# A change to a kernel

A Trainium2 kernel in raw Bass. Each change is traced through the code before it is run; then its result is given, and at the end why.

## The inputs

From the reference program:

~~~python
kernel_name = 'mk_seq_preln_d2_jaxref_r8_393f93'
~~~

The reference program's inputs, by name, type and shape:

~~~text
L0_attn_x: float32 [16, 512, 128]
L0_attn_w_dw: float32 [128, 3]
L0_attn_w_pw: float32 [128, 128]
L0_attn_w_qkv: float32 [384, 128]
L0_attn_w_o: float32 [128, 128]
L0_attn_w_gate: float32 [128, 128]
L0_attn_b_gate: float32 [128]
L0_attn_ln_g: float32 [128]
L0_attn_ln_b: float32 [128]
L0_attn_w_moe_gate: float32 [4, 128]
L0_attn_w1: float32 [4, 512, 128]
L0_attn_b1: float32 [4, 512]
L0_attn_w2: float32 [4, 128, 512]
L0_attn_b2: float32 [4, 128]
L0_ffn_gate_w: float32 [8, 128]
L0_ffn_expert_w1: float32 [8, 128, 256]
L0_ffn_expert_w2: float32 [8, 256, 128]
L0_ffn_ln_gamma: float32 [128]
L0_ffn_ln_beta: float32 [128]
L1_attn_Wq: float32 [128, 128]
L1_attn_Wk: float32 [128, 128]
L1_attn_Wv: float32 [128, 128]
L1_ffn_wr: float32 [128, 8]
L1_ffn_br: float32 [8]
L1_ffn_w1: float32 [8, 128, 512]
L1_ffn_b1: float32 [8, 512]
L1_ffn_w2: float32 [8, 512, 128]
L1_ffn_b2: float32 [8, 128]
~~~

## The kernel

This version passes the check below. Parts that the changes do not touch are left out, as marked.

~~~python
from contextlib import ExitStack
from dataclasses import dataclass
import numpy as np
import concourse.bass as bass
from concourse import mybir
F32 = mybir.dt.float32
F32R = mybir.dt.float32r
BF16 = mybir.dt.bfloat16
I32 = mybir.dt.int32
U32 = mybir.dt.uint32
ALU = mybir.AluOpType
ACT = mybir.ActivationFunctionType
AX = mybir.AxisListType
P = 128
BATCHES = 16
SEQ = 512
CT = SEQ // P
TOKENS = BATCHES * SEQ
TILES = TOKENS // P
HEADS, HD = 16, 8
MOE = 4
MOE_CHUNKS = 512 // P
EXPERTS = 8
# ... lines 24 to 33 stand in the diff
ROWS = EXPERTS * REGION + SPARE
NO_TOKEN = 9000.0
@dataclass
class SimpleWhere:
    index: object
    row: object
# ... lines 40 to 44 left out
def _columns():
    at = 0
    for name, n in [("pw", P), ("q", P), ("k", P), ("v", P), ("o", P), ("gate", P),
# ... lines 48 to 56 left out
def _const_columns():
    at = 0
    for name, n in [("ident", P), ("cos", SEQ), ("sin", SEQ), ("tri", P), ("block", P),
                    ("heads", HEADS), ("before", P), ("ids", TILES), ("iota", EXPERTS),
                    ("region", EXPERTS), ("slots", NSLOT)]:
# ... lines 62 to 65 left out
def program(nc, x, xt, wsmall, consts, w1t, w2t, wr0, wr1, out):
    rows_dram = [nc.dram_tensor(f"rows{i}", (ROWS, ROW[i]), F32, kind="Internal").ap() for i in range(2)]
# ... lines 68 to 70 left out
    mid_dram = nc.dram_tensor("mid", (NSLOT * SLOT, P), F32, kind="Internal").ap()
    with ExitStack() as ctx:
        def sb(name, shape, dt=F32):
            return ctx.enter_context(nc.sbuf_tensor(name, shape, dt))
# ... lines 75 to 77 left out
        before = sb("before", [P, P], BF16)
# ... lines 79 to 82 left out
        slot_row = sb("slot_row", [P, NSLOT], I32)
        slot_expert = sb("slot_expert", [P, NSLOT], I32)
# ... lines 85 to 94 left out
        scattered = [[ctx.enter_context(nc.semaphore(f"scattered{layer}_{u}")) for u in range(RINGS[layer])] for layer in range(2)]
        stored = [[ctx.enter_context(nc.semaphore(f"stored{layer}_{u}")) for u in range(DEPTH)] for layer in range(2)]
        shared = dict(nc=nc, X=X, w=w, c=c, PS=PS, before=before, ones=ones,
                      minus_half=minus_half, eps=eps, scratch=scratch)
        slots = dict(slot_row=slot_row, slot_expert=slot_expert, where=where)
        with ExitStack() as front, ExitStack() as sems:
            H = front.enter_context(nc.sbuf_tensor("H", [P, TOKENS], F32))
# ... lines 102 to 105 left out
            mixture(sems=sems, H=H, LG=LG, raw1=raw1, w1_in=w1_in, gates_dram=gates_dram, w2t=w2t, rows=rows_dram[0], scattered=scattered[0], **slots, **shared)
        clear_semaphores(nc)
        with ExitStack() as sems:
            routed(0, sems=sems, rows=rows_dram[0], weights=wr0, dest=mid_dram, stored=stored[0], **slots, **shared)
            softmax_attention(sems=sems, mid=mid_dram, rows=rows_dram[1], scattered=scattered[1], **slots, **shared)
            routed(1, sems=sems, rows=rows_dram[1], weights=wr1, dest=out, stored=stored[1], **slots, **shared)
# ... lines 112 to 116 left out
def after_previous(eng, sem, b, per=1):
    if not (isinstance(b, int) and b == 0):
        eng.wait_ge(sem, b * per)
# ... lines 120 to 122 left out
def attention_front(nc, sems, X, w, c, PS, before, ones, minus_half, eps, scratch, H, LG, raw1, w1_in, w1t, wsmall, consts, W, C, x, xt, z_dram, den_dram):
    with ExitStack() as ctx:
        def sb(name, shape, dt=F32):
            return ctx.enter_context(nc.sbuf_tensor(name, shape, dt))
        def sem(name):
            return sems.enter_context(nc.semaphore("a_" + name))
# ... lines 129 to 169 left out
        weights_in = sem("weights_in"); consts_in = sem("consts_in"); made = sem("made")
# ... lines 171 to 207 left out
        def since(b, n):
            return not isinstance(b, int) or b >= n
# ... lines 210 to 224 left out
        def _(sp):
            def load(b):
                after_previous(sp, x_in, b, 16)
                src = x[bass.ds(b, 1), :, :].rearrange("o (c p) d -> p (o c) d", p=P)
                sp.dma_start(columns(H, b).rearrange("p (c d) -> p c d", c=CT), src).then_inc(x_in, 16)
                sp.dma_start(columns(XT, b), xt[:, bass.ds(b * SEQ, SEQ)]).then_inc(xt_in, 16)
            def stack(b, u, between):
                for which, (src, dst, signal) in enumerate([(qphi, qr, q_stacked), (kphi, kr, k_stacked)]):
# ... lines 233 to 235 left out
                    sp.wait_ge(phi_ready, 2 * b + which + 1)
# ... lines 237 to 252 left out
            sp.dma_start(C[:, :], consts).then_inc(consts_in, 16)
            load(1)
            stages(sp, steps)
            for q in range(MOE):
                sp.dma_start(raw1[:, q * SEQ:(q + 1) * SEQ], w1t[:, q * SEQ:(q + 1) * SEQ]).then_inc(w1_in[q], 16)
            sp.wait_ge(x_in, 16 * BATCHES)
# ... lines 259 to 333 left out
        def _(pe):
# ... lines 335 to 367 left out
            def scores(b, u, t, f):
# ... lines 369 to 379 left out
                for g in range(4):
                    for j in range(4):
                        rows, cols = slice(32 * j, 32 * j + HD), slice(t * P, (t + 1) * P)
# ... lines 383 to 394 left out
            def weigh(b, u, t):
                if t == 0:
                    after_previous(pe, attn_ready, b)
                else:
                    pe.wait_ge(state_ready, 3 * b + t)
                    nc.tensor.matmul(PS[:, 5, t * P:(t + 1) * P], state[:, t - 1, :],
                                     qphi[:, u, t * P:(t + 1) * P], start=True, stop=False, skip_group_check=True)
                for j in range(4):
                    if j == 3:
                        pe.wait_ge(last_ready, 4 * b + t + 1)
                    else:
                        pe.wait_ge(am_ready, 12 * b + 3 * t + j + 1)
                    for g in range(4):
                        mm = nc.tensor.matmul(PS[32 * g:32 * g + 32, 5, t * P:(t + 1) * P],
                                              vm[:, u, t, j, 32 * g:32 * g + 32],
                                              am[:, j, g * P:(g + 1) * P],
                                              start=(t == 0 and j == 0), stop=(j == 3), skip_group_check=True)
                    mm.then_inc(am_used, 1)
# ... lines 413 to 424 left out
            def gate(b, u):
                if since(b, 2):
                    pe.wait_ge(lg_ready, b + (-1))
                pe.wait_ge(denT_ready, b + 1)
                pe.wait_ge(delta_ready, b + 1)
                nc.tensor.matmul(PS[:, 7, :], w("gate"), delta[:, u, :], start=True, stop=True).then_inc(gate_psum, 1)
# ... lines 431 to 503 left out
        def _(act):
            act.dma_start(W[:, :], wsmall).then_inc(weights_in, 16)
# ... lines 506 to 555 left out
            def exps(b, n):
                act.wait_ge(rot_summed, 2 * b + n + 1)
                nc.scalar.activation(ex[:, n, :], rot[:, n, 0, :], ACT.Exp)
                nc.scalar.activation(rot[:, n, 1, :], rot[:, n, 0, :], ACT.Relu).then_inc(exp_ready, 1)
# ... lines 560 to 652 left out
        def _(dve):
# ... lines 654 to 707 left out
            def close(b):
                dve.wait_ge(wo_psum, b + 1)
                dve.wait_ge(th_ready, b + 1)
                after_previous(dve, x2_copied, b)
                nc.vector.scalar_tensor_tensor(x2T[:, :], th[:, :], 1.0, PS[:, 7, :], ALU.add, ALU.mult).then_inc(x2_step, 1)
                dve.wait_ge(x2_step, 2 * b + 1)
                dve.wait_ge(x1_copied, b + 1)
                nc.vector.tensor_tensor(x2T[:, :], x2T[:, :], x1c[:, :], ALU.add).then_inc(x2_step, 1)
# ... lines 716 to 728 left out
            def make_taps():
                dve.wait_ge(consts_in, 16)
                nc.vector.tensor_copy(before[:, :], c("before"))
                dve.wait_ge(weights_in, 16)
# ... lines 733 to 791 left out
def mixture(nc, sems, X, w, c, PS, before, ones, minus_half, eps, scratch, H, LG, raw1, w1_in, gates_dram, w2t, rows, slot_row, slot_expert, where, scattered):
    with ExitStack() as ctx:
        def sb(name, shape, dt=F32):
            return ctx.enter_context(nc.sbuf_tensor("m_" + name, shape, dt))
        def sem(name):
            return sems.enter_context(nc.semaphore("m_" + name))
# ... lines 798 to 802 left out
        gate = sb("gate", [P, MOE, TILES])
# ... lines 804 to 820 left out
        s_used = sem("s_used"); out_psum = sem("out_psum"); oe_ready = sem("oe_ready"); with_x = sem("with_x"); carried = sem("carried"); summed = sem("summed"); back_psum = sem("back_psum")
        x_ready = sem("x_ready")
# ... lines 823 to 825 left out
        routing = Routing(0, ctx, nc, sems, X, w, c, PS, before, ones, minus_half, eps, scratch, rows, slot_row, slot_expert, where,
# ... lines 827 to 842 left out
        def two_before(eng, sem, b, e):
            if e >= 2 or not isinstance(b, int) or b:
                eng.wait_ge(sem, MOE * b + (e - 1))
# ... lines 846 to 853 left out
        def wait_high(eng, b, n):
            e, k = divmod(n, MOE_CHUNKS)
            vector_so_far = len(ROUNDED) * e + sum(r <= k for r in ROUNDED)
            if by_vector(n):
                eng.wait_ge(rounded, MOE * len(ROUNDED) * b + vector_so_far)
            else:
                eng.wait_ge(sh_ready, (N - MOE * len(ROUNDED)) * b + n + 1 - vector_so_far)
        def wait_used(eng, b, n):
            e, k = divmod(n, MOE_CHUNKS)
            if k == MOE_CHUNKS - 1:
                eng.wait_ge(out_psum, MOE * b + e + 1)
            else:
                eng.wait_ge(s_used, (N - MOE) * b + e * (MOE_CHUNKS - 1) + k + 1)
        @block.sync
        def _(sp):
            for q in range(MOE):
                sp.dma_start(raw2[:, q * SEQ:(q + 1) * SEQ], w2t[:, q * SEQ:(q + 1) * SEQ]).then_inc(w2_in[q], 16)
            sp.wait_ge(gT_ready, 1)
            sp.dma_start(gates_dram.rearrange("(h e) t p -> (e t) h p", h=2), gT[:, :, :]).then_inc(gates_out, 16)
            sp.wait_ge(gates_out, 16)
            def one(b, v, p, r, tp, tr):
                if b is not None:
                    if isinstance(b, int) and b == 1:
                        sp.wait_ge(w_split, 2 * MOE)
                    if not isinstance(b, int) or b >= 2:
                        sp.wait_ge(oe_ready, MOE * (b + (-1)))
                    src = gates_dram[:, bass.ds(b * CT, CT), :].rearrange("e t p -> e (t p)").unsqueeze(0)
                    sp.dma_start(gb[v][:, :, :], src.to_broadcast([P, MOE, SEQ])).then_inc(gb_in[v], 16)
# ... lines 882 to 884 left out
        def _(pool):
            routing.pool_begin(pool)
            def sums(b, e, v):
                acc = oe[:, total_of(v), :]
                if e == 1:
                    pool.wait_ge(oe_ready, MOE * b + 1)
                    nc.gpsimd.tensor_tensor(carrier[:, :], minus_half[:, :], minus_half[:, :], ALU.mult).then_inc(carried, 1)
                    nc.gpsimd.tensor_tensor(acc, acc, XT[:, bass.ds(b * SEQ, SEQ)], ALU.add).then_inc(with_x, 1)
# ... lines 893 to 908 left out
        def _(pe):
# ... lines 910 to 924 left out
            def down(b, n):
                e, k = divmod(n, MOE_CHUNKS)
                bank = PS[:, 3 + e % 2, :]
                if k == 0:
                    two_before(pe, oe_ready, b, e)
                f = slice(n * P, (n + 1) * P)
                if first(b) and k == 0:
                    pe.wait_ge(w_split, 2 * e + 2)
                wait_high(pe, b, n)
                nc.tensor.matmul(bank, w2h[:, f], Sh[:, n % 4, :], start=(k == 0), stop=False)
                nc.tensor.matmul(bank, w2l[:, f], Sh[:, n % 4, :], start=False, stop=False)
                pe.wait_ge(sl_ready, N * b + n + 1)
                last = nc.tensor.matmul(bank, w2h[:, f], Sl[:, n % 4, :], start=False, stop=(k == MOE_CHUNKS - 1))
                if k == MOE_CHUNKS - 1:
                    last.then_inc(out_psum, 1)
                else:
                    last.then_inc(s_used, 1)
# ... lines 942 to 954 left out
            def one(b, v, p, r, tp, tr):
                for n in range(N):
# ... lines 957 to 960 left out
                    lagging = chunk(b, p, n, 3)
# ... lines 962 to 969 left out
        def _(act):
# ... lines 971 to 976 left out
            nc.scalar.activation(gate[:, :, :], gate[:, :, :], ACT.Exp).then_inc(exp_done, 1)
            high(raw2, w2h, w2_in, 0)
            nc.scalar.preload_act_table(ACT.Silu)
            def copy_back(p):
                act.wait_ge(back_psum, p + 1)
                nc.scalar.activation(X[:, bass.ds(p * CT, CT), :], PS[:, 7, :].rearrange("p (c d) -> p c d", c=CT),
                                     ACT.Copy).then_inc(x_ready, 1)
# ... lines 984 to 1015 left out
        def _(dve):
            def split_first(b, v):
                rows = H[:, bass.ds(b * SEQ, SEQ)]
                nc.vector.tensor_copy(HH[:, v, :], rows).then_inc(parts, 1)
            def split_second(b, v):
                rows = H[:, bass.ds(b * SEQ, SEQ)]
                dve.wait_ge(parts, 2 * b + 1)
                nc.vector.tensor_tensor(HL[:, v, :], rows, HH[:, v, :].bitcast(F32), ALU.subtract).then_inc(parts, 1)
# ... lines 1024 to 1032 left out
            nc.vector.tensor_tensor(gate[:, :, :], by_expert, wide(top[:, :]), ALU.subtract).then_inc(gate_step, 1)
# ... lines 1034 to 1037 left out
            nc.vector.tensor_reduce(total[:, :], gate[:, :, :].rearrange("p e t -> p t e"), AX.X, ALU.add).then_inc(gate_step, 1)
# ... lines 1039 to 1041 left out
            nc.vector.tensor_tensor(gate[:, :, :], gate[:, :, :], wide(top[:, :]), ALU.mult).then_inc(gates_ready, 1)
            low(raw2, w2h, w2l, 0, 1)
            routing.dve_begin(dve)
            def gated(b, e, v):
                dve.wait_ge(out_psum, MOE * b + e + 1)
                if e == 0:
                    dve.wait_ge(gb_in[v], 8 * (b + (2 - v)) if isinstance(b, int) else 8 * b + 8 * (2 - v))
                    if not isinstance(b, int) or b >= 2:
                        dve.wait_ge(back_psum, b + (-1))
                elif not isinstance(b, int) or b:
# ... lines 1052 to 1054 left out
            def one(b, v, p, r, tp, tr):
                for n in range(N):
                    if b is not None:
# ... lines 1058 to 1066 left out
                        if isinstance(b, int) and b == 0 and n % 2 == 1 and n < 12:
# ... lines 1068 to 1072 left out
                    more = b is not None and not (isinstance(b, int) and b == BATCHES - 1)
                    if n % 4 == 3:
                        lagging = chunk(b, p, n, 7)
                        if lagging:
                            gated(lagging[0], lagging[1] // 4, v if n >= 7 else 1 - v)
# ... lines 1078 to 1095 left out
class Routing:
    def __init__(self, layer, ctx, nc, sems, X, w, c, PS, before, ones, minus_half, eps, scratch, rows, slot_row, slot_expert, where,
                 bank, scattered, x_ready):
        self.layer, self.nc, self.X, self.c, self.before, self.ones = layer, nc, X, c, before, ones
        self.minus_half, self.eps, self.scratch, self.rows = minus_half, eps, scratch, rows
        self.slot_row, self.slot_expert, self.where, self.x_ready = slot_row, slot_expert, where, x_ready
        width = ROW[layer]
        self.buffers = buffers = len(scattered)
        self.router = w(f"router{layer}")
        self.bias = w("br1")
        self.bank = PS[:, bank, :]
        def sb(name, shape, dt=F32):
            return ctx.enter_context(nc.sbuf_tensor(f"r{layer}_" + name, shape, dt))
        def sem(name):
            return sems.enter_context(nc.semaphore(f"r{layer}_" + name))
# ... lines 1111 to 1114 left out
        self.row = sb("row", [P, buffers, CT, width])
# ... lines 1116 to 1121 left out
        self.hot32 = sb("hot32", [P, CT, EXPERTS])
        self.soft = sb("soft", [P, 3, CT, EXPERTS])
        self.small = sb("small", [P, 4, CT])
        self.shift = sb("shift", [P, CT])
        self.base = sb("base", [P, EXPERTS])
# ... lines 1127 to 1133 stand in the diff
        self.ends = sb("ends", [P, EXPERTS])
        self.jump = sb("jump", [P, EXPERTS])
        self.slot_at = sb("slot_at", [P, NSLOT])
        self.number = sb("number", [P, NSLOT])
        self.skipped = sb("skipped", [P, NSLOT])
        self.over = sb("over", [P, EXPERTS, NSLOT])
        self.passed = sb("passed", [P, NSLOT, EXPERTS])
# ... lines 1141 to 1166 left out
        self.padded = sem("padded")
        self.table = sem("table")
    def dve_begin(self, dve):
        nc = self.nc
        nc.vector.tensor_copy(self.base[:, :], self.c("region")).then_inc(self.place_step, 1)
        if not self.layer:
            nc.vector.memset(self.where.index[:, :], 0)
        nc.vector.memset(self.row[:, :, :, P:ROW[self.layer]], 0.0).then_inc(self.place_step, 1)
        dve.wait_ge(self.place_step, 2)
    def dve_statistics(self, dve, b, u, turn):
        nc = self.nc
        wait_apart(dve, nc, self.x_ready, b + 1, self.scratch)
        for t in range(CT):
            xt = self.X[:, bass.ds(b * CT + t, 1), :].rearrange("p o d -> p (o d)")
# ... lines 1181 to 1185 left out
    def dve_normalise(self, dve, b, u, turn):
        nc = self.nc
        dve.wait_ge(self.rstd_ready, b + 1)
        if not isinstance(turn, int) or turn:
            dve.wait_ge(self.scattered[u], 16 * CT * turn)
        for t in range(CT):
            xt = self.X[:, bass.ds(b * CT + t, 1), :].rearrange("p o d -> p (o d)")
# ... lines 1193 to 1200 left out
    def dve_largest(self, dve, b, u, turn):
# ... lines 1202 to 1206 left out
        if self.layer:
# ... lines 1208 to 1217 left out
        if not self.layer:
# ... lines 1219 to 1221 left out
    def dve_pick(self, dve, b, u, turn):
# ... lines 1223 to 1225 left out
        if self.layer:
# ... lines 1227 to 1269 left out
    def dve_end(self, dve):
# ... lines 1271 to 1273 left out
        nc.vector.tensor_scalar(self.slot_at[:, :], self.c("slots"), float(SLOT), None, ALU.mult).then_inc(table, 1)
# ... lines 1275 to 1284 left out
        nc.vector.tensor_scalar(self.jump[:, :], self.tiles[:, :], -float(SLOT), float(REGION), ALU.mult, ALU.add).then_inc(table, 1)
# ... lines 1286 to 1292 left out
        nc.vector.tensor_scalar(self.slot_expert[:, :], self.number[:, :], float(EXPERTS - 1), None, ALU.min).then_inc(table, 1)
# ... lines 1294 to 1300 left out
    def pool_begin(self, pool):
        nc = self.nc
        nc.gpsimd.memset(self.padding[:, :, :], 0.0).then_inc(self.ve_done, 1)
        pool.wait_ge(self.ve_done, 1)
        if self.layer:
            nc.gpsimd.memset(self.padding[:, :, COL_ID:COL_ID + 1], NO_TOKEN).then_inc(self.cleared, 1)
# ... lines 1307 to 1309 left out
    def pool_inverse_deviation(self, pool, b, u, turn):
# ... lines 1311 to 1314 left out
        if self.layer:
            after_previous(pool, self.xn_ready, b)
        nc.gpsimd.tensor_tensor(self.rstd[:, :], self.ve[:, :], self.minus_half[:, :], ALU.pow).then_inc(self.rstd_ready, 1)
    def pool_scatter(self, pool, b, u, turn):
        nc = self.nc
        if not self.layer:
            pool.wait_ge(self.tv_ready, b + 1)
        pool.wait_ge(self.pos_ready, b + 1)
        if self.layer:
# ... lines 1324 to 1326 left out
        for t in range(CT):
            nc.gpsimd.indirect_dma_start(
                out=self.rows, out_offset=bass.IndirectOffsetOnAxis(ap=self.posi[:, u, t:t + 1], axis=0),
# ... lines 1330 to 1334 left out
    def act_normalise(self, act, b, u, turn):
        nc = self.nc
        act.wait_ge(self.shift_ready, b + 1)
        if not isinstance(turn, int) or turn:
            act.wait_ge(self.scattered[u], 16 * CT * turn)
        nc.scalar.activation(self.row[:, u, :, COL_ID:COL_ID + 1], self.c("ids")[:, bass.ds(b * CT, CT)].unsqueeze(2), ACT.Copy)
        for t in range(CT):
            xt = self.X[:, bass.ds(b * CT + t, 1), :].rearrange("p o d -> p (o d)")
# ... lines 1343 to 1385 left out
        act.wait_ge(self.soft_ready, b + 1)
        self.nc.scalar.activation(self.soft[:, 1, :, :], self.soft[:, 0, :, :], ACT.Silu)
        self.nc.scalar.activation(self.soft[:, 2, :, :], self.soft[:, 0, :, :], ACT.Silu, scale=-1.0).then_inc(self.exp_ready, 1)
    def act_copy_x(self, act, b, u, turn):
        nc = self.nc
# ... lines 1391 to 1405 stand in the diff
    chunks = (2, 4)[layer]
    B1 = 2 * chunks * P
    B2 = B1 + chunks
    with ExitStack() as ctx:
        def sb(name, shape, dt=F32):
            return ctx.enter_context(nc.sbuf_tensor(f"f{layer}_" + name, shape, dt))
        def sem(name):
            return sems.enter_context(nc.semaphore(f"f{layer}_" + name))
        row = sb("row", [P, DEPTH, 2, ROW[layer]])
        wt = sb("wt", [P, DEPTH, weights.shape[2]])
        xT = sb("xT", [P, 2, SLOT])
        hid = sb("hid", [P, 2, chunks, SLOT])
# ... lines 1418 to 1424 left out
        res = sb("res", [P, DEPTH, 2, P])
        token = sb("token", [P, DEPTH, 2], I32)
        told = sb("told", [P, CT])
        rows_in = [sem(f"rows_in{u}") for u in range(DEPTH)]
        weights_in = [sem(f"weights_in{u}") for u in range(DEPTH)]
        xT_psum = sem("xT_psum"); xT_ready = sem("xT_ready"); h_psum = sem("h_psum")
        hid_ready = sem("hid_ready"); out_psum = sem("out_psum"); y_ready = sem("y_ready"); stats = sem("stats")
        mv_ready = sem("mv_ready"); ve_done = sem("ve_done"); rstd_ready = sem("rstd_ready")
        xb_ready = sem("xb_ready"); centred_ready = sem("centred_ready")
        found = sem("found"); res_ready = sem("res_ready"); told_done = sem("told_done")
        block = ctx.enter_context(nc.Block(no_gpsimd_drain=True))
        ident = c("ident")
        def over_slots(eng, step):
# ... lines 1438 to 1448 stand in the diff
            return isinstance(s, int) and s == NSLOT - 1
# ... lines 1450 to 1461 stand in the diff
                             res[:, u:u + 2, :, :]).then_inc(stored[u + 1], 16)
            if layer:
                over_slots(sp, lambda s, u, turn: load(s, u))
            else:
                for s in range(NSLOT):
# ... lines 1467 to 1476 stand in the diff
                pool.wait_ge(mv_ready, s + 1)
                nc.gpsimd.tensor_tensor(ve[:, v, :], mv[:, v, :, 1], eps[:, 0:2], ALU.add).then_inc(ve_done, 1)
                pool.wait_ge(ve_done, s + 1)
                nc.gpsimd.tensor_tensor(rstd[:, v, :], ve[:, v, :], minus_half[:, 0:2], ALU.pow).then_inc(rstd_ready, 1)
            def store(s, u):
                pool.wait_ge(res_ready, s + 1)
                after_previous(pool, told_done, s)
                nc.gpsimd.tensor_tensor(told[:, :], minus_half[:, :], minus_half[:, :], ALU.mult).then_inc(told_done, 1)
                for a in range(2):
                    nc.gpsimd.indirect_dma_start(
                        out=dest, out_offset=bass.IndirectOffsetOnAxis(ap=token[:, u, a:a + 1], axis=0),
                        in_=res[:, u, a, :], in_offset=None, bounds_check=TOKENS - 1, oob_is_err=False).then_inc(stored[u], 16)
            def step(s, u, turn):
                if layer:
                    store(s, u)
                    return
                inverse_deviation(s, u % 2)
# ... lines 1494 to 1500 stand in the diff
                pe.wait_ge(rows_in[u], 16 * (turn + 1))
                for a in range(2):
                    mm = nc.tensor.transpose(PS[:, u % 2, a * P:(a + 1) * P], row[:, u, a, 0:P], ident)
                mm.then_inc(xT_psum, 1)
            def up(s, u, turn):
                pe.wait_ge(weights_in[u], 16 * (turn + 1))
                pe.wait_ge(xT_ready, s + 1)
                for f in range(chunks):
                    bank, half = divmod(f, 2)
                    mm = nc.tensor.matmul(PS[:, 2 + 2 * (u % 2) + bank, half * SLOT:(half + 1) * SLOT],
                                          wt[:, u, f * P:(f + 1) * P], xT[:, u % 2, :], start=True, stop=True)
                mm.then_inc(h_psum, 1)
            def down(s, u):
                pe.wait_ge(hid_ready, s + 1)
                if since(s, 2):
                    pe.wait_ge(res_ready if layer else y_ready, s - 1)
                v = u % 2
                for a in range(2):
                    for f in range(chunks):
                        mm = nc.tensor.matmul(PS[:, 6 + v, a * P:(a + 1) * P], hid[:, v, f, a * P:(a + 1) * P],
                                              wt[:, u, (chunks + f) * P:(chunks + f + 1) * P],
                                              start=(f == 0), stop=(f == chunks - 1))
                mm.then_inc(out_psum, 1)
            turn_rows(0, 0, 0)
            def step(s, u, turn):
                if not last(s):
                    turn_rows(s + 1, (u + 1) % DEPTH, turn + (u + 1) // DEPTH)
                up(s, u, turn)
# ... lines 1529 to 1537 stand in the diff
                nc.scalar.activation(xT[:, v, :], PS[:, v, 0:SLOT], ACT.Copy).then_inc(xT_ready, 1)
            def gelu(s, u):
                act.wait_ge(h_psum, s + 1)
                if since(s, 2):
                    act.wait_ge(out_psum, s - 1)
                v = u % 2
                if layer:
                    for f in range(chunks):
                        bank, half = divmod(f, 2)
                        ins = nc.scalar.activation(hid[:, v, f, :], PS[:, 2 + 2 * v + bank, half * SLOT:(half + 1) * SLOT],
                                                   ACT.Gelu, bias=wt[:, u, B1 + f:B1 + f + 1])
# ... lines 1549 to 1551 left out
            def gate(s, u, turn):
                act.wait_ge(out_psum, s + 1)
                if since(s, 2):
                    act.wait_ge(centred_ready, s - 1)
                v = u % 2
                for a in range(2):
                    ins = nc.scalar.activation(y[:, v, a, :], PS[:, 6 + v, a * P:(a + 1) * P], ACT.Copy,
                                               scale=row[:, u, a, COL_TV:COL_TV + 1])
                ins.then_inc(y_ready, 1)
            copy_xT(0, 0)
            def step(s, u, turn):
                if not last(s):
                    copy_xT(s + 1, (u + 1) % 2)
# ... lines 1565 to 1573 stand in the diff
                dve.wait_ge(rows_in[u], 16 * (turn + 1))
                if since(s, DEPTH):
                    dve.wait_ge(stored[u], 32 * turn)
                nc.vector.tensor_copy(token[:, u, :].unsqueeze(2), row[:, u, :, COL_ID:COL_ID + 1])
            def add_x(s, u, turn):
                v = u % 2
                dve.wait_ge(weights_in[u], 16 * (turn + 1))
                if since(s, 2):
                    dve.wait_ge(res_ready, s - 1)
                nc.vector.tensor_tensor(xb[:, v, :, :], row[:, u, :, COL_X:COL_X + P],
                                        wt[:, u, B2:B2 + P].unsqueeze(1).to_broadcast([P, 2, P]), ALU.add).then_inc(xb_ready, 1)
                dve.wait_ge(xb_ready, s + 1)
                dve.wait_ge(out_psum, s + 1)
                nc.vector.tensor_tensor(res[:, u, :, :], PS[:, 6 + v, 0:SLOT].rearrange("p (a d) -> p a d", a=2),
                                        xb[:, v, :, :], ALU.add).then_inc(res_ready, 1)
# ... lines 1589 to 1601 left out
            def statistics(s, u):
                v = u % 2
                if since(s, 2):
                    dve.wait_ge(res_ready, s - 1)
# ... lines 1606 to 1612 left out
            def close(s, u, turn):
                v = u % 2
                if since(s, DEPTH):
                    dve.wait_ge(stored[u | 1], 16 * turn)
                dve.wait_ge(mv_ready, s + 1)
                for a in range(2):
                    ins = nc.vector.scalar_tensor_tensor(centred[:, v, a, :], y[:, v, a, :], mv[:, v, a, 0:1], w("gamma"),
                                                         ALU.subtract, ALU.mult)
                ins.then_inc(centred_ready, 1)
                dve.wait_ge(centred_ready, s + 1)
                dve.wait_ge(rstd_ready, s + 1)
                for a in range(2):
                    ins = nc.vector.scalar_tensor_tensor(res[:, u, a, :], centred[:, v, a, :], rstd[:, v, a:a + 1],
                                                         w("beta"), ALU.mult, ALU.add)
                ins.then_inc(res_ready, 1)
            def step(s, u, turn):
                if layer:
                    take_token(s, u, turn)
                    add_x(s, u, turn)
                    return
                statistics(s, u)
                if since(s, 1):
                    close(s + (-1), (u - 1) % DEPTH, turn - (u == 0))
            if not layer:
# ... lines 1637 to 1643 stand in the diff
            return ctx.enter_context(nc.sbuf_tensor("s_" + name, shape, dt))
        def sem(name):
            return sems.enter_context(nc.semaphore("s_" + name))
        qk = sb("qk", [P, P])
        st = sb("st", [P, CT, 6])
# ... lines 1649 to 1671 left out
        pT_psum = sem("pT_psum"); pT_ready = sem("pT_ready"); out_psum = sem("out_psum")
        inv_done = sem("inv_done"); x_ready = sem("x_ready")
        block = ctx.enter_context(nc.Block(no_gpsimd_drain=True))
        ident = c("ident")
        routing = Routing(1, ctx, nc, sems, X, w, c, PS, before, ones, minus_half, eps, scratch, rows, slot_row, slot_expert, where,
                          bank=7, scattered=scattered, x_ready=x_ready)
# ... lines 1678 to 1681 left out
        def over_steps(eng, step):
            for b in range(STEPS[0], LOOP[0]):
                step(b, b % 2, b % 4, (b - 2) // 4)
            with eng.Fori(0, (LOOP[1] - LOOP[0]) // 4) as i:
                for k in range(4):
                    step(i * 4 + (LOOP[0] + k), (LOOP[0] + k) % 2, (LOOP[0] + k) % 4, i + 1)
            for b in range(LOOP[1], STEPS[1]):
                step(b, b % 2, b % 4, (b - 2) // 4)
        def exists(b):
            return not isinstance(b, int) or 0 <= b < BATCHES
        def tile(b, t, lag):
            b, t = (b, t - lag) if t >= lag else (b + (-1), t - lag + CT)
            return (b, t) if exists(b) else None
        def not_first(b, t, n):
            return not isinstance(b, int) or CT * b + t >= n
        @block.sync
        def _(sp):
            routing.sp_padding(sp)
        @block.gpsimd
        def _(pool):
            def inverse_deviations(b):
                parts = slice(0 if exists(b + 2) else 1, 2 if exists(b + (-1)) else 1)
                shape = [P, parts.stop - parts.start, CT]
                if exists(b + 2):
                    pool.wait_ge(ln_stats, b + 3)
                    if not isinstance(b, int) or b >= -1:
                        pool.wait_ge(xn_ready, b + 2)
                if exists(b + (-1)):
                    pool.wait_ge(routing.ln_stats, b)
                    if not isinstance(b, int) or b >= 2:
# ... lines 1712 to 1717 left out
            def fetch(b, u):
                if not isinstance(b, int) or b >= 2:
                    pool.wait_ge(added, b + (-1))
                nc.gpsimd.tensor_copy(where_now[:, u, :], where.index[:, bass.ds(b * CT, CT)]).then_inc(located, 1)
                pool.wait_ge(located, b + 1)
                nc.gpsimd.tensor_tensor(told[:, :], minus_half[:, :], minus_half[:, :], ALU.mult).then_inc(told_done, 1)
                for t in range(CT):
                    nc.gpsimd.indirect_dma_start(
                        out=G[:, u, t, :], out_offset=None, in_=mid,
                        in_offset=bass.IndirectOffsetOnAxis(ap=where_now[:, u, t:t + 1], axis=0)).then_inc(fetched[u], 16)
            def step(b, u, ring, turn):
                if exists(b + 3):
                    fetch(b + 3, 1 - u)
                ending = isinstance(b, int) and b == BATCHES
                if ending:
                    inverse_deviations(b)
                if exists(b + (-3)):
                    routing.pool_scatter(pool, b + (-3), (ring - 3) % 4, None)
                if (exists(b + 2) or exists(b + (-1))) and not ending:
                    inverse_deviations(b)
            routing.pool_begin(pool)
            over_steps(pool, step)
            routing.pool_end(pool)
        @block.tensor
        def _(pe):
# ... lines 1743 to 1773 left out
            def weigh(b, u, t):
                pe.wait_ge(pT_ready, CT * b + t + 1)
                if t == 0:
                    pe.wait_ge(v_ready, b + 1)
                    if not_first(b, 0, 2 * CT):
                        pe.wait_ge(x_ready, b + (-1))
                for m in range(CT):
                    mm = nc.tensor.matmul(PS[:, OUT[u], t * P:(t + 1) * P], probT[:, t % 2, m * P:(m + 1) * P], v[:, u, m, :],
                                          start=(m == 0), stop=(m == CT - 1))
                mm.then_inc(out_psum, 1)
            def step(b, u, ring, turn):
# ... lines 1785 to 1793 stand in the diff
                    if t == 1 and exists(b + 1):
                        turn_xn(b + 1)
                    if t == 2 and exists(b + (-2)):
# ... lines 1797 to 1802 stand in the diff
                        project(b + 1, 1 - u)
                    if t == 3 and exists(b + 1):
                        values(b + 1, 1 - u)
            over_steps(pe, step)
        @block.scalar
        def _(act):
# ... lines 1809 to 1818 left out
            def exps(b, u, t):
                act.wait_ge(max_ready, CT * b + t + 1)
                if not_first(b, t, 2):
                    act.wait_ge(pT_psum, CT * b + (t - 1))
                if t == 0 and not_first(b, 0, 2 * CT):
                    act.wait_ge(inv_done, b + (-1))
                nc.scalar.activation(prob[:, t % 2, :], PS[:, 2 + t % 2, :], ACT.Exp, bias=nmax[:, t:t + 1],
                                     accum_out=total[:, u, t:t + 1]).then_inc(prob_ready, 1)
            def copy_p(b, t):
                act.wait_ge(pT_psum, CT * b + t + 1)
                if not_first(b, t, 2):
                    act.wait_ge(out_psum, CT * b + (t - 1))
# ... lines 1831 to 1841 stand in the diff
                        copy_x(b + 1, 1 - u)
                    if t == 2 and exists(b + (-2)):
                        routing.act_copy_xT(act, b + (-2), u, None)
                    if t == 2 and exists(b + 1):
                        copy_y(b + 1, 1 - u)
                    if t == 3 and exists(b + (-2)):
                        routing.act_copy_x(act, b + (-2), (ring - 2) % 4, None)
                    if t == 3 and exists(b + 1):
                        copy_v(b + 1, 1 - u)
            over_steps(act, step)
            routing.pad(act, range(EXPERTS // 2, EXPERTS))
        @block.vector
        def _(dve):
            dve.wait_ge(qk_psum, 1)
            nc.vector.tensor_copy(qk[:, :], PS[:, 1, 0:P]).then_inc(qk_ready, 1)
            def stats(b, u):
                dve.wait_ge(fetched[u], 8 * CT * b + 8 * CT * (2 - u))
                xb = X[:, bass.ds(b * CT, CT), :]
                nc.vector.tensor_tensor(xb, xb, G[:, u, :, :], ALU.add).then_inc(added, 1)
                wait_apart(dve, nc, added, b + 1, apart[:, 0:1])
                for t in range(CT):
                    nc.vector.bn_stats(st[:, t, :], X[:, bass.ds(b * CT + t, 1), :].rearrange("p o d -> p (o d)")).then_inc(ln, 1)
# ... lines 1864 to 1867 left out
            def normalise(b):
                dve.wait_ge(rstd_ready, b + 1)
                after_previous(dve, xT_psum, b)
                for t in range(CT):
                    xt = X[:, bass.ds(b * CT + t, 1), :].rearrange("p o d -> p (o d)")
# ... lines 1873 to 1879 left out
            def residual(b, u):
# ... lines 1881 to 1883 left out
                dve.wait_ge(out_psum, CT * b + CT)
                for t in range(CT):
                    xt = X[:, bass.ds(b * CT + t, 1), :].rearrange("p o d -> p (o d)")
                    ins = nc.vector.scalar_tensor_tensor(xt, PS[:, OUT[u], t * P:(t + 1) * P], inverse[:, t:t + 1], xt,
                                                         ALU.mult, ALU.add)
                ins.then_inc(x_ready, 1)
            def step(b, u, ring, turn):
                for t in range(CT):
                    if exists(b):
                        largest(b, t)
                    if t == 0 and exists(b + 1):
                        normalise(b + 1)
                    if t == 0 and exists(b + (-2)):
                        routing.dve_shift(dve, b + (-2), u, None)
                    if t == 1 and exists(b + (-3)):
                        routing.dve_place(dve, b + (-3), (ring - 3) % 4, None)
                    if t == 1 and exists(b + (-1)):
                        residual(b + (-1), 1 - u)
                    if t == 2 and exists(b + 2):
                        stats(b + 2, u)
                    if t == 2 and exists(b + (-1)):
                        routing.dve_statistics(dve, b + (-1), 1 - u, None)
                    if t == 3 and exists(b + (-2)):
                        routing.dve_largest(dve, b + (-2), u, None)
                        routing.dve_pick(dve, b + (-2), u, None)
            routing.dve_begin(dve)
            over_steps(dve, step)
# ... lines 1911 to 1914 left out
def _constants():
# ... lines 1916 to 1930 left out
    t["slots"] = np.broadcast_to(np.arange(NSLOT), (P, NSLOT))
    return np.concatenate([np.asarray(t[n], np.float32) for n in CCOLS], axis=1)
def _layout(i):
# ... lines 1934 to 1936 left out
    rows = lambda a: np.broadcast_to(a, (P, a.shape[-1]))
    t = {
        "pw": i["L0_attn_w_pw"].T, "q": qkv[:P][nat].T, "k": qkv[P:2 * P][nat].T, "v": qkv[2 * P:].T, "o": i["L0_attn_w_o"].T, "gate": i["L0_attn_w_gate"].T,
# ... lines 1940 to 1943 left out
        "router1": i["L1_ffn_wr"], "br1": rows(i["L1_ffn_br"]),
# ... lines 1945 to 1969 left out
~~~

## The check

Each version is built for the chip and then run in the instruction-level simulator with its race detector on. The run must end, and the outputs must be finite and agree with the reference within bounds. A version can fail by a data race, a semaphore race, a deadlock, NaN or inf, wrong values, a read of memory that it has not written, or a refusal by the build. The simulator fills memory that was never written with NaN and refuses most reads of bytes that still belong to an earlier tile.

## Change 1, to the kernel above

~~~diff
--- before.py
+++ after.py
@@ -24,10 +24,11 @@
 LN_EPS = 1e-5
 ROW = (132, 260)
 COL_TV = 128
-COL_X, COL_ID = 128, 257
+COL_ID, COL_X = 128, 132
+PADDED = 132
 SLOT = 256
 REGION = TOKENS + SLOT
-NSLOT = 40
+NSLOT = 39
 DEPTH = 8
 RINGS = (2, 4)
 SPARE = (NSLOT - TOKENS // SLOT) * SLOT
@@ -1127,7 +1128,7 @@
         self.place = sb("place", [P, 2, CT, EXPERTS])
         self.pos = sb("pos", [P, CT])
         self.posi = sb("posi", [P, buffers, CT], I32)
-        self.padding = sb("padding", [P, 2, width])
+        self.padding = sb("padding", [P, 2, PADDED])
         self.told = sb("told", [P, CT])
         self.got = sb("got", [P, EXPERTS])
         self.tiles = sb("tiles", [P, EXPERTS])
@@ -1391,15 +1392,17 @@
         nc.scalar.activation(self.row[:, u, :, COL_X:COL_X + P], self.X[:, bass.ds(b * CT, CT), :], ACT.Copy).then_inc(self.x_copied, 1)
     def sp_padding(self, sp):
         sp.wait_ge(self.cleared, 1)
+        if self.layer:
+            sp.wait_ge(self.x_ready, 1)
         spare = self.rows[EXPERTS * REGION:, :].rearrange("(n p) r -> p n r", p=P)
         for s in range(SPARE // SLOT):
-            sp.dma_start(spare[:, 2 * s:2 * s + 2, :], self.padding[:, :, :]).then_inc(self.padded, 16)
+            sp.dma_start(spare[:, 2 * s:2 * s + 2, 0:PADDED], self.padding[:, :, :]).then_inc(self.padded, 16)
         self.pad(sp, range(0, EXPERTS // 2))
     def pad(self, eng, experts):
         eng.wait_ge(self.ends_ready, 1)
         for e in experts:
             end = eng.value_load(self.padi[0:1, e:e + 1], min_val=e * REGION, max_val=e * REGION + TOKENS)
-            eng.dma_start(self.rows[bass.ds(end, SLOT), :].rearrange("(n p) r -> p n r", p=P),
+            eng.dma_start(self.rows[bass.ds(end, SLOT), 0:PADDED].rearrange("(n p) r -> p n r", p=P),
                           self.padding[:, :, :]).then_inc(self.padded, 16)
         eng.wait_ge(self.padded, 16 * (SPARE // SLOT + EXPERTS))
 def routed(layer, nc, sems, X, w, c, PS, before, ones, minus_half, eps, scratch, rows, weights, dest, slot_row, slot_expert, where, stored):
@@ -1438,11 +1441,13 @@
             turns = NSLOT // DEPTH
             for s in range(DEPTH):
                 step(s, s, 0)
-            with eng.Fori(1, turns - 1) as i:
+            with eng.Fori(1, turns) as i:
                 for u in range(DEPTH):
                     step(i * DEPTH + u, u, i)
-            for u in range(DEPTH):
-                step(NSLOT - DEPTH + u, u, turns - 1)
+            for s in range(turns * DEPTH, NSLOT):
+                step(s, s % DEPTH, turns)
+        TURNS = -(-NSLOT // DEPTH)
+        LAST = (NSLOT - 1) % DEPTH
         def since(s, n):
             return not isinstance(s, int) or s >= n
         def last(s):
@@ -1450,12 +1455,15 @@
         @block.sync
         def _(sp):
             def load(s, u):
+                with_weights = layer == 1 or s % 2 == 0
                 r = sp.value_load(slot_row[0:1, bass.ds(s, 1)], min_val=0, max_val=ROWS - SLOT)
-                e = sp.value_load(slot_expert[0:1, bass.ds(s, 1)], min_val=0, max_val=EXPERTS - 1)
+                if with_weights:
+                    e = sp.value_load(slot_expert[0:1, bass.ds(s, 1)], min_val=0, max_val=EXPERTS - 1)
                 if since(s, DEPTH):
                     sp.wait_ge(res_ready, s - (DEPTH - 1))
                 sp.dma_start(row[:, u, :, :], rows[bass.ds(r, SLOT), :].rearrange("(p a) r -> p a r", a=2)).then_inc(rows_in[u], 16)
-                sp.dma_start(wt[:, u, :], weights[bass.ds(e, 1), :, :].rearrange("o p n -> (o p) n")).then_inc(weights_in[u], 16)
+                if with_weights:
+                    sp.dma_start(wt[:, u, :], weights[bass.ds(e, 1), :, :].rearrange("o p n -> (o p) n")).then_inc(weights_in[u], 16)
             def store_pair(s, u):
                 sp.wait_ge(res_ready, s + 2)
                 sp.dma_start(dest[s * SLOT:(s + 2) * SLOT, :].rearrange("(n p a) d -> p n a d", n=2, a=2),
@@ -1467,10 +1475,13 @@
                     load(s, s % DEPTH)
                     if s >= DEPTH and s % 2:
                         store_pair(s - DEPTH - 1, (s - 1) % DEPTH)
-                for u in range(0, DEPTH, 2):
-                    store_pair(NSLOT - DEPTH + u, u)
+                for s in range(NSLOT - 1 - DEPTH, NSLOT - 1, 2):
+                    store_pair(s, s % DEPTH)
+                sp.wait_ge(res_ready, NSLOT)
+                sp.dma_start(dest[(NSLOT - 1) * SLOT:NSLOT * SLOT, :].rearrange("(p a) d -> p a d", a=2),
+                             res[:, LAST, :, :]).then_inc(stored[LAST + 1], 16)
                 for u in range(1, DEPTH, 2):
-                    sp.wait_ge(stored[u], 16 * NSLOT // DEPTH)
+                    sp.wait_ge(stored[u], 16 * TURNS)
         @block.gpsimd
         def _(pool):
             def inverse_deviation(s, v):
@@ -1494,7 +1505,7 @@
             over_slots(pool, step)
             if layer:
                 for u in range(DEPTH):
-                    pool.wait_ge(stored[u], 32 * NSLOT // DEPTH)
+                    pool.wait_ge(stored[u], 32 * (TURNS if u <= LAST else TURNS - 1))
         @block.tensor
         def _(pe):
             def turn_rows(s, u, turn):
@@ -1529,9 +1540,17 @@
                 if since(s, 1):
                     down(s + (-1), (u - 1) % DEPTH)
             over_slots(pe, step)
-            down(NSLOT - 1, DEPTH - 1)
+            down(NSLOT - 1, LAST)
         @block.scalar
         def _(act):
+            def load_weights(s, u):
+                e = act.value_load(slot_expert[0:1, bass.ds(s, 1)], min_val=0, max_val=EXPERTS - 1)
+                if since(s, DEPTH):
+                    act.wait_ge(out_psum, s - (DEPTH - 1))
+                act.dma_start(wt[:, u, :], weights[bass.ds(e, 1), :, :].rearrange("o p n -> (o p) n")).then_inc(weights_in[u], 16)
+            if not layer:
+                for s in range(1, DEPTH - 1, 2):
+                    load_weights(s, s)
             nc.scalar.preload_act_table(ACT.Gelu)
             def copy_xT(s, v):
                 act.wait_ge(xT_psum, s + 1)
@@ -1565,9 +1584,11 @@
                 gelu(s, u)
                 if not layer and since(s, 1):
                     gate(s + (-1), (u - 1) % DEPTH, turn)
+                if not layer and u % 2 == 0 and not (isinstance(s, int) and s + DEPTH > NSLOT):
+                    load_weights(s + (DEPTH - 1), (u - 1) % DEPTH)
             over_slots(act, step)
             if not layer:
-                gate(NSLOT - 1, DEPTH - 1, None)
+                gate(NSLOT - 1, LAST, None)
         @block.vector
         def _(dve):
             def take_token(s, u, turn):
@@ -1637,7 +1658,7 @@
                 find_tokens(dve)
             over_slots(dve, step)
             if not layer:
-                close(NSLOT - 1, DEPTH - 1, NSLOT // DEPTH - 1)
+                close(NSLOT - 1, LAST, TURNS - 1)
 def softmax_attention(nc, sems, X, w, c, PS, before, ones, minus_half, eps, scratch, mid, rows, slot_row, slot_expert, where, scattered):
     with ExitStack() as ctx:
         def sb(name, shape, dt=F32):
@@ -1785,9 +1806,6 @@
                 for t in range(CT):
                     if exists(b):
                         score(b, u, t)
-                    lagging = tile(b, t, 2)
-                    if lagging:
-                        weigh(lagging[0], u if t >= 2 else 1 - u, lagging[1])
                     lagging = tile(b, t, 1)
                     if lagging:
                         attend(*lagging)
@@ -1797,6 +1815,9 @@
                         routing.pe_turn(pe, b + (-2), (ring - 2) % 4, None)
                     if t == 3 and exists(b + (-2)):
                         routing.pe_scores(pe, b + (-2), u, None)
+                    lagging = tile(b, t, 2)
+                    if lagging:
+                        weigh(lagging[0], u if t >= 2 else 1 - u, lagging[1])
                     if t == 0 and exists(b + (-3)):
                         routing.pe_count(pe, b + (-3), 1 - u, None)
                     if t == 2 and exists(b + 1):
@@ -1831,11 +1852,11 @@
                 nc.scalar.activation(probT[:, t % 2, :], PS[:, 4 + t % 2, :], ACT.Copy).then_inc(pT_ready, 1)
             def step(b, u, ring, turn):
                 for t in range(CT):
-                    if exists(b):
-                        exps(b, u, t)
                     lagging = tile(b, t, 1)
                     if lagging:
                         copy_p(*lagging)
+                    if exists(b):
+                        exps(b, u, t)
                     if t == 0 and exists(b + (-2)):
                         routing.act_normalise(act, b + (-2), (ring - 2) % 4, turn)
                     if t == 1 and exists(b + 1):
~~~

### Trace

1. The hunks.
- Constants: `COL_ID, COL_X = 128, 132`, new `PADDED = 132`, `NSLOT` 40 to 39, so `SPARE` = (39 − 32)·256 = 1792.
- `padding` becomes `[P, 2, 132]`; in layer 1 it was 260 wide.
- `sp_padding` gains `wait_ge(self.x_ready, 1)` for layer 1; it and `pad` write only columns `0:PADDED` of `rows`.
- `over_slots`: `Fori(1, turns)`, tail 32 to 38; new `TURNS` = 5, `LAST` = 6.
- `load`: SP loads `wt` in layer 0 for even slots only.
- Final stores: pairs, one single store on `stored[7]`, new counts.
- `down`, `gate`, `close` tails use `LAST`.
- New `load_weights` on ACT: `wt`, `weights_in`, `out_psum`.
- PE `weigh` moves later; ACT `copy_p` moves ahead of `exps`.

2. Row layout. Layer 1 rows are 260 wide: normalised values in 0:128, id in column 128, x in 132:260, which ends at the row's edge. `dve_begin` zeroes `row[:, :, :, P:ROW]` before `act_normalise` and `act_copy_x` fill it, so scattered token rows are written in full. `COL_TV` also equals 128, but the printed use is `gate`, called only under `not layer`. Lines 1227 to 1269, from inside `dve_pick` on, are left out.

3. Who writes columns 132:260 of padding rows in `rows1`? `rows_dram[1]` is `kind="Internal"`, shape `(ROWS, 260)`. Its printed writers are the indirect scatter (token rows only), `sp_padding` and `pad`. The last two now write `0:PADDED`. Columns 132:260 of the spare rows, and of the 256 rows after each expert's end, have no writer, so the simulator holds NaN there.

4. Who reads them? `load` copies whole rows: `row[:, u, :, :]` from `rows[bass.ds(r, SLOT), :]`. With 8192 tokens and 39 slots of 256 rows, 9984 rows are loaded, of which 1792 are not tokens, whatever the routing. The DMA moves those NaN columns into `row`. Then `add_x` computes `xb = row[:, u, :, COL_X:COL_X + P] + wt[...]` and `res = PS[:, 6 + v, ...] + xb`. Both tiles get NaN in the padding rows. The first slot that holds the end of an expert's tokens meets this.

5. Does the NaN reach `out`? `turn_rows` transposes `row[:, u, a, 0:P]`, which padding sets to 0, so no matmul sees NaN. Both adds are elementwise, so token rows stay clean. The id column of padding holds `NO_TOKEN` = 9000, written at column 128, inside the 132 columns. `store` scatters with `bounds_check=TOKENS - 1, oob_is_err=False`, so those rows are dropped. The output can stay finite, yet the DMA reads unwritten DRAM and VectorE computes NaN from it. The Trainium skill does not say how such a read is treated; the check states that never-written memory is filled with NaN. In layer 0 the row is 132 wide and padding covers it all.

6. Are 39 slots enough? The sum of ceil(n_e/256) over 8 experts is below 32 + 8, so at most 39. `SPARE // SLOT` = 7 spare blocks; `padded` is awaited at 16·(7 + 8) = 240, which equals 7 + 4 + 4 DMAs. The table code that maps unused slots to spare rows is left out.

7. `over_slots` by hand. `turns` = 4: slots 0 to 7 with turn 0, `Fori(1, 4)` gives 8 to 31, tail 32 to 38 with u 0 to 6 and turn 4. At s = 31 PE calls `turn_rows(32, 0, 4)`, waiting `rows_in[0]` ≥ 80, the fifth load. `last(38)` stops the look-ahead. Every slot is visited once.

8. Weight loads in layer 0. The SP loop uses integer s, and layer 1 short-circuits `s % 2`. ACT preloads slots 1, 3, 5. Even steps load s + 7: s = 0 gives slot 7, s = 30 gives slot 37, and s = 32 has 40 > 39 and is skipped. All odd slots 1 to 37 are loaded once, so `weights_in[u]` reaches 16·(turn + 1). For overwrite: step s = 2 loads slot 9 into buffer 1 after `out_psum` ≥ 2, which is `down(1)`, the last PE reader; the Trainium skill, "PSUM — Partial Sum Buffer", states that matmuls complete in program order, so `up(1)` is done too. `gelu(1)`, whose layer 0 branch is left out, precedes `down(1)` through `hid_ready`. `gate(1)` just before already waited for `out_psum` ≥ 2, so the new wait cannot block. A dynamic DMA on ACT exists already in `pad`; register use of four `value_load` calls per loop body cannot be summed from the printed lines.

9. Layer 0 stores. In the loop odd s = 9 to 37 store pairs 0, 2, …, 28. The tail `range(30, 38, 2)` stores pairs 30, 32, 34, 36 from buffers 6, 0, 2, 4. `stored[1]`, `[3]`, `[5]` each get 5 DMAs; `stored[7]` gets pairs 6, 14, 22, 30 and the single slot 38, also 5, matching 80. Can two DMAs be in flight on `stored[7]` under an inner wait? `close(38, 6, 4)` waits `stored[7]` ≥ 64 before raising `res_ready` to 39, and the single store waits for 39. That orders them. Pair 30 needs only `res_ready` ≥ 32, and load 38 needs 31, so no cycle forms.

10. Layer 1 stores. Buffers 0 to 6 serve 5 slots (160), buffer 7 serves 4 (128), as the pool's final waits demand.

11. `wait_ge(self.x_ready, 1)` on SP. `residual(0)` depends on fetch, attention and `out_psum`, none of which waits on `padded` in the printed lines. Layer 0 skips the wait.

12. Reordering in `softmax_attention`. PE at tile n now runs score(n), attend(n−1), weigh(n−2); ACT runs copy_p(n−1), exps(n). `copy_p(n−1)` waits `pT_psum` ≥ n from attend(n−1) and `out_psum` ≥ n − 2 from weigh(n−3), issued one tile earlier. weigh(n−2) needs copy_p(n−2), also a tile earlier. attend(n−1) needs exps(n−1) from ACT's previous tile. `pe_turn` at t = 2 and `pe_scores` at t = 3 now precede `weigh`; their ACT partner at t = 2, `act_copy_xT`, follows copy_p and exps, whose PE work is issued earlier; exps also waits for VectorE's `max_ready`. `probT` reuse is held by the `out_psum` wait and `prob` by the `pT_psum` wait. The bodies of `score` and `attend` are left out; the printed waits show no cycle.

13. Weighing. Counts, stores and reorderings close on printed lines. The open finding is steps 3 to 5: on every schedule `routed(1, ...)` loads unwritten columns 132:260 of padding rows and `add_x` turns them into NaN in `xb` and `res`. Since the DRAM bytes are NaN-filled and only copied, the likeliest first report is NaN met on the way, at the load or at `add_x`. A report as an unwritten read ranks second, and a pass remains possible because the bounds check drops those rows. The forecast is failure by NaN.

Verdict before the run: it produces NaN or inf (chance of passing: 25 in 100).

### Result

The version produced NaN or inf.

~~~text
NonfiniteError: rows1 has 29824 nan elements, 44.80769230769231%
~~~

## Trying a fix

Steps 3 and 4 found this. 29824 elements at 44.8077% mean 66560 = 256·260, one slot that `load` takes from `rows1`. 29824 = 233·128: 233 padding rows, each missing columns 132:260. The three `PADDED` widths are the fault, so full-width padding returns; layer 0 never lacked any.

~~~diff
--- before.py
+++ after.py
@@ -26,5 +26,4 @@
 COL_TV = 128
 COL_ID, COL_X = 128, 132
-PADDED = 132
 SLOT = 256
 REGION = TOKENS + SLOT
@@ -1129,5 +1128,5 @@
         self.pos = sb("pos", [P, CT])
         self.posi = sb("posi", [P, buffers, CT], I32)
-        self.padding = sb("padding", [P, 2, PADDED])
+        self.padding = sb("padding", [P, 2, width])
         self.told = sb("told", [P, CT])
         self.got = sb("got", [P, EXPERTS])
@@ -1397,5 +1396,5 @@
         spare = self.rows[EXPERTS * REGION:, :].rearrange("(n p) r -> p n r", p=P)
         for s in range(SPARE // SLOT):
-            sp.dma_start(spare[:, 2 * s:2 * s + 2, 0:PADDED], self.padding[:, :, :]).then_inc(self.padded, 16)
+            sp.dma_start(spare[:, 2 * s:2 * s + 2, :], self.padding[:, :, :]).then_inc(self.padded, 16)
         self.pad(sp, range(0, EXPERTS // 2))
     def pad(self, eng, experts):
@@ -1403,5 +1402,5 @@
         for e in experts:
             end = eng.value_load(self.padi[0:1, e:e + 1], min_val=e * REGION, max_val=e * REGION + TOKENS)
-            eng.dma_start(self.rows[bass.ds(end, SLOT), 0:PADDED].rearrange("(n p) r -> p n r", p=P),
+            eng.dma_start(self.rows[bass.ds(end, SLOT), :].rearrange("(n p) r -> p n r", p=P),
                           self.padding[:, :, :]).then_inc(self.padded, 16)
         eng.wait_ge(self.padded, 16 * (SPARE // SLOT + EXPERTS))
~~~

Every padding and spare row now receives all 260 columns, zero except the id at 128, so `load` and `add_x` meet finite values. The `padded` count stays 240, and the tile has the width that passed before the change. The failing load lies in layer 1 of `routed`, so the new weight loads and the reordered attention ran before it; only the tail counts of layer 1 are untested, and steps 7 and 10 close them. Chance of passing: 87 in 100.

The patched version passed the check.

The run confirms that full-width padding ends the NaN report in the simulator; the patched version was not run on a chip. The patch cures the fault and gives up the narrow padding tile and writes. It keeps `COL_ID, COL_X = 128, 132` and the other hunks. The forecast's "only the tail counts of layer 1 are untested" is false: layer 1's `take_token` and `add_x` with the moved columns had not been shown to finish either.

## Why change 1 failed

The deciding rule is drawn from the message and the size it implies, since the message mentions no read: NaN in a DRAM range being read stops the run, whether or not it reaches `out`. Before the change, full-width padding protected the row DMA of `load`.

By the printed lines only the checker objects (not run on a chip): after `load`, those columns pass only through the elementwise adds of `add_x`, and `store` drops the rows through `bounds_check=TOKENS - 1`.

The trace in hindsight. Steps 3 and 4 decided it, and they hold. Step 13 left the place open, "at the load or at `add_x`"; the message names the DRAM tensor, which points to the load. It also settles step 5's doubt: dropping the rows later does not avoid the report. Steps 2, 6, 8 and 12 rested partly on left-out lines, so step 13's "Counts, stores and reorderings close on printed lines" claims too much. The patched version keeps the new column order, 39 slots, `load_weights` and the reorderings, so their doubts close for the build and the simulator. The trace named no second fault, and the runs showed none.

To carry over. When a change narrows a write into an internal DRAM tensor, compare the part that all its writers together still cover with the part that each later DMA reads. The check reported NaN in such a range here although the rows were to be discarded afterwards.
